# A change to a kernel

A Trainium2 kernel in Tile for eight cores. Each change is traced through the code before it is run; then its result is given, and at the end why.

## The inputs

From the reference program:

~~~python
kernel_name = 'mk_adj_resnorm_d1_adj_r2_177c25'
_drawn_inputs = setup_float32
def setup_float32(seed: int=0):
    np.random.seed(seed)
    _w = jnp.asarray
    def _rec_inputs():
        import jax
        import jax.numpy as jnp
        _gk = jax.random.key(0)
        x = -0.0002928 + 1 * jax.random.normal(jax.random.fold_in(_gk, 1), (4096, 256), jnp.float32)
        _a = jax.random.bernoulli(jax.random.fold_in(_gk, 2), 0.000976562, (4096, 4096))
        _a = jnp.logical_or(_a, jnp.eye(4096, dtype=bool))
        _af = _a.astype(jnp.float32)
        adj = _af
        return (x, adj)
    x, adj = _rec_inputs()
    def _L0_gnn_setup():
        import jax, jax.numpy as jnp
        import numpy as np
        N = 4096
        F_IN = 256
        F_OUT = 256
        DENSITY = 0.01
        key = jax.random.key(0)
        k_x, k_adj, k_w, k_b = jax.random.split(key, 4)
        input_features = jax.random.normal(k_x, (N, F_IN), dtype=jnp.float32)
        adj = (jax.random.uniform(k_adj, (N, N)) < DENSITY).astype(jnp.float32)
        idx = jnp.arange(N)
        adj = adj.at[idx, idx].set(1.0)
        W = jax.random.normal(k_w, (F_IN, F_OUT), dtype=jnp.float32) / np.sqrt(F_IN)
        b = jax.random.normal(k_b, (F_OUT,), dtype=jnp.float32) * 0.01
        return {'input_features': input_features, 'adj': adj, 'W': W, 'b': b}
    _L0_gnn_all = _L0_gnn_setup()
    _L0_gnn_in = {k: v for k, v in _L0_gnn_all.items() if k in ('W', 'b')}
    del _L0_gnn_all
    return {'x': x, 'adj': adj, 'L0_gnn_W': _L0_gnn_in['W'], 'L0_gnn_b': _L0_gnn_in['b']}
def setup_float32(seed=0):
    import zlib
    import numpy as np
    out = dict(_drawn_inputs(seed))
    spreads = {}
    factors = {'L0_gnn_b': 5.607}
    for name, (base, spread) in spreads.items():
        noise = np.random.default_rng([zlib.crc32(name.encode()), seed]).standard_normal(out[name].shape)
        drawn = base * np.exp(spread * noise) if base else spread * noise
        out[name] = jnp.asarray(drawn.astype(out[name].dtype))
    for name, factor in factors.items():
        out[name] = (out[name] * factor).astype(out[name].dtype)
    return out
def setup_inputs():
    return {k: jnp.asarray(v).astype(jnp.bfloat16) for k, v in setup_float32(0).items()}
~~~

## The kernel

This version passes the check below.

~~~python
import contextlib
import ml_dtypes
import numpy as np
import concourse.bass as bass
from concourse import mybir
from concourse.libnrt import (
    PhysicalAddress,
    get_dma_mask_from_physical,
    logical_to_physical_core_id,
)
BF16 = mybir.dt.bfloat16
F32 = mybir.dt.float32
U32 = mybir.dt.uint32
ALU = mybir.AluOpType
ACTF = mybir.ActivationFunctionType
AX = mybir.AxisListType
ENG = mybir.EngineType
N, F = 4096, 256
ROWS = N // 8
XW = 2 * F + 2
YW = F + 2
YP = 384
def input_shard_spec():
    return {"adj": (("hbm", "core_a"), "core_b")}
def _phys(arm, rank):
    return logical_to_physical_core_id(
        arm.logical - arm.logical % 8 + rank, arm.node_id_4, trn_type="TRN2"
    )
def _target(arm, rank):
    phys = _phys(arm, rank)
    pa = PhysicalAddress.from_phys(phys)
    return dict(
        pid=pa.pnc,
        routing_id=pa.rid,
        dma_engine_mask=get_dma_mask_from_physical(arm.pa.phys, phys),
    )
def _incs(arm, rank):
    return bin(get_dma_mask_from_physical(_phys(arm, rank), arm.pa.phys)).count("1")
def _slot(rank):
    return 4 * ((rank // 2) % 2) + 2 * (rank % 2) + rank // 4
PARTS = [(1, 4), (4, 8)]
def _part(slot):
    return [lo <= slot < hi for lo, hi in PARTS].index(True)
def kernel(tc, ins, outs):
    nc = tc.nc
    x, adj = ins["x"], ins["adj"]
    W, b = ins["L0_gnn_W"], ins["L0_gnn_b"]
    out = outs[0]
    cst = np.zeros((128, 256), np.float32)
    msk = np.zeros((128, 6), np.float32)
    cst[:, :128] = np.eye(128)
    for i in range(128):
        for j in range(4):
            cst[32 * j + (i % 64) // 2, 128 + i] = 1.0
        msk[i, 2 * (i // 64) + i % 2] = 1.0
        msk[i, 4 + i % 2] = 1.0
    cst_dram = nc.inline_tensor(cst.astype(ml_dtypes.bfloat16), name="cst_c")
    msk_dram = nc.inline_tensor(msk, name="msk_c")
    km_np = np.zeros((2, 128, 2), np.float32)
    km_np[0, :, 0] = 1.0
    km_np[1, :, 1] = 1.0
    km_dram = nc.inline_tensor(km_np, name="km_c")
    with (
        tc.sbuf_pool(name="sb", bufs=1) as sb,
        tc.sbuf_pool(name="jk", bufs=2) as jk,
        tc.psum_pool(name="ps", bufs=1) as psp,
    ):
        U = [(wh, r, s) for s in range(2) for r in range(2) for wh in range(2)]
        X, B, AT = {}, {}, {}
        for s in range(2):
            X[s] = sb.tile([128, 4, XW], BF16, name=f"X{s}")
        for u in U:
            B[u] = [sb.tile([128, 4, 256], BF16, name="B%d%d%d%d" % (*u, h)) for h in range(2)]
            if u not in U[2:4]:
                AT[u] = sb.tile([128, 4, 256], U32, name="AT%d%d%d" % u)
        ATP = sb.tile([128, 2, 4, 256], U32, name="ATP")
        AT[U[2]], AT[U[3]] = ATP[:, 0], ATP[:, 1]
        def tl(nm, shape, dt=F32):
            return sb.tile(shape, dt, name=nm)
        cs = tl("cs", [128, 256])
        csb = tl("csb", [128, 256], BF16)
        msk_t = tl("msk", [128, 6])
        ident, spread, idb = cs[:, 0:128], cs[:, 128:256], csb[:, 0:128]
        smask, par = msk_t[:, 0:4], msk_t[:, 4:6]
        km = tl("km", [128, 2])
        qsel = tl("qsel", [128, 4], BF16)
        xres = [tl(f"xres{r}", [128, 2, F], BF16) for r in range(2)]
        Wt = tl("Wt", [128, 3, F], BF16)
        wz = tl("wz", [128, 512], BF16)
        eps = tl("eps", [128, 1])
        warm = tl("warm", [128, 1])
        gate = tl("gate", [1, 2])
        pd = tl("pd", [128, 3, 8])
        pd2 = tl("pd2", [128, 2, 2, 8])
        pdT = tl("pdT", [128, 32])
        pdr = tl("pdr", [128, 32])
        pdrT = tl("pdrT", [128, 32])
        pdm = tl("pdm", [128, 2, 4, 4])
        dg0 = tl("dg0", [128, 2])
        dg1 = tl("dg1", [128, 2])
        dg = [dg0, dg1]
        dsb = tl("dsb", [128, 128])
        fold4 = tl("fold4", [128, 4, 256], BF16)
        fold2 = tl("fold2", [128, 2, 256], BF16)
        fold1 = tl("fold1", [128, 256], BF16)
        halves = [tl(f"half{h}", [128, 2, 256], BF16) for h in range(2)]
        dTs = tl("dTs", [16, 128])
        drv = tl("drv", [128, 128])
        epsd = [tl(f"epsd{r}", [128, 2]) for r in range(2)]
        rdeg = [tl(f"rdeg{r}", [128, 2]) for r in range(2)]
        psend = [tl(f"psend{m}", [128, YW], BF16) for m in range(4)]
        prx = [tl(f"prx{m}", [128, YW], BF16) for m in range(4)]
        ybf = [tl(f"ybf{m}", [128, YP], BF16) for m in range(4)]
        gath = [tl(f"gath{m}", [128, 8, F], BF16) for m in range(4)]
        yo = [tl(f"yo{m}", [128, F], BF16)[:] if m < 3 else gath[m][:, 0] for m in range(4)]
        nc.vector.memset(wz[:], 0.0)
        for s in range(2):
            nc.vector.memset(X[s][:, :, 0 : XW : XW - 1], 1.0)
        nc.vector.memset(eps[:], 1e-5)
        nc.vector.memset(qsel[:], 0.0)
        for q in range(4):
            nc.vector.memset(qsel[32 * q : 32 * q + 32, q : q + 1], 1.0)
        nc.vector.memset(dsb[:], 0.0)
        nc.vector.memset(drv[:], 0.0)
        for m in range(4):
            nc.vector.memset(ybf[m][:, YW:YP], 0.0)
        nc.vector.memset(Wt[:, 2, :], 0.0)
        kv = (nc.vector.partition_id() // 2) % 2
        nc.vector.memset(gate[:, bass.ds(kv, 1)], 0.0)
        ctx = contextlib.ExitStack()
        with ctx:
            ctx.enter_context(
                tc.manual_schedule(
                    engines={ENG.PE, ENG.DVE, ENG.Activation, ENG.Pool, ENG.SP}
                )
            )
            rows = adj[:, :].rearrange(
                "(v r h i) (q s w) -> v r s h q i w", v=2, r=2, h=2, i=128, q=4, s=2
            )
            av = {(v, 0): rows[v][0] for v in range(2)}
            def load_a(u, hs=(0, 1)):
                wh, r, s = u
                for h in hs:
                    nc.sync.dma_start(out=B[u][h][:], in_=av[wh, r][s][h])
            def half_x(pid):
                return x[bass.ds(((pid // 2) % 2) * 2048, 2048), :].rearrange(
                    "(q s t c e) f -> s q c t (e f)", q=4, s=2, t=4, c=32, e=2
                )
            def load_xt(s, t, eng, xh):
                eng.dma_start(out=X[s][:, t, 1 : 2 * F + 1], in_=xh[s][:, :, t, :])
            load_a(U[0])
            pa = nc.scalar.partition_id()
            ka = (pa // 2) % 2
            nc.scalar.activation(warm[:], eps[:], ACTF.Abs_reciprocal_sqrt, bias=eps[:, 0:1])
            xa = half_x(pa)
            load_xt(0, 0, nc.scalar, xa)
            load_xt(0, 2, nc.scalar, xa)
            pg = nc.gpsimd.partition_id()
            xg = half_x(pg)
            load_xt(0, 1, nc.gpsimd, xg)
            cc = ctx.enter_context(
                tc.collective(
                    replica_groups=[list(range(8))],
                    shared_outs=[pdr[:], drv[:]] + [t[:] for t in prx + gath],
                    sems=15,
                )
            )
            pid = nc.sync.partition_id()
            nc.sync.dma_start(
                out=km[:],
                in_=km_dram[bass.ds((pid // 2) % 2, 1), :, :].rearrange("o p c -> (o p) c"),
            )
            load_a(U[1])
            xs = half_x(pid)
            load_xt(0, 3, nc.sync, xs)
            k = (pid // 2) % 2
            is0 = pid == 0
            for wh in range(2):
                off = (1 - k) * ROWS if wh == 0 else k * ROWS
                av[wh, 1] = adj[bass.ds(off + 256, 256), :].rearrange(
                    "(h i) (q s w) -> s h q i w", h=2, i=128, q=4, s=2
                )
            load_a(U[2])
            load_a(U[3])
            load_xt(1, 0, nc.sync, xs)
            load_a(U[4], (0,))
            load_xt(1, 1, nc.sync, xs)
            load_xt(1, 2, nc.sync, xs)
            load_xt(1, 3, nc.sync, xs)
            load_a(U[4], (1,))
            load_a(U[5])
            load_a(U[6])
            load_a(U[7])
            for h in range(0, 128, 32):
                nc.sync.dma_start(out=csb[h : h + 32, :], in_=cst_dram[h : h + 32, :])
            nc.sync.dma_start(out=msk_t[:], in_=msk_dram[:, :])
            bv = b[:].rearrange("(o f) -> o f", o=1)
            wv = W[:, :].rearrange("(h p) f -> p h f", p=128)
            nc.sync.dma_start(out=Wt[1:128, 0:2, :], in_=wv[0:127])
            nc.sync.dma_start(out=Wt[0:1, 1:3, :], in_=wv[127:128])
            nc.sync.dma_start(out=Wt[0:1, 0, :], in_=bv)
            nc.sync.dma_start(out=Wt[1:2, 2, :], in_=bv)
            own = (pid % 2) * 2048 + (pid // 4) * 1024 + k * 512
            def load_rows(r):
                nc.gpsimd.memset(xres[r][0:1, :, 0:1], 0.0)
                for m in range(2):
                    nc.sync.dma_start(
                        out=xres[r][:, m, :], in_=x[bass.ds(own + 256 * r + 128 * m, 128), :]
                    )
            accA = [psp.tile([128, 2, 512], F32, name=f"A{m}") for m in range(2)]
            accB = [
                [psp.tile([128, 512], F32, name=f"B{wh}{m}") for m in range(2)] for wh in range(2)
            ]
            dps = accB[1][1][:, 272 : 272 + 8].rearrange("p (q k) -> p q k", k=2)
            started = set()
            def acc(u, m):
                return accA[m][:, u[0], :] if u[1] == 0 else accB[u[0]][m][:]
            def compare(u, h, t=None):
                v = B[u][h][:].rearrange("p g w -> p (g w)")
                if t is not None:
                    v = B[u][h][:, :, 128 * t : 128 * t + 128]
                nc.vector.tensor_scalar(v, v, 0.0, None, op0=ALU.not_equal)
            def transp(u, h, t0=0, t1=4):
                src = B[u][h][:].rearrange("p g w -> p (g w)").bitcast(U32)
                src = src.rearrange("p (g t c) -> p t g c", g=4, t=4)[:, t0:t1]
                dst = AT[u][:, t0:t1, 128 * h : 128 * h + 128]
                nc.vector.transpose(dst.rearrange("p t (a g) -> p t g a", g=4), src)
            def degact(at, i, g=1):
                v = at.rearrange("p g t i -> p (g t i)").bitcast(BF16)
                v = v.rearrange("p (g t i z) -> p t z g i", g=g, t=4, z=2)
                for t in range(4):
                    for z in range(2):
                        junk = jk.tile([128, 2, 256], BF16, name="junk")
                        n = 2 * t + z
                        nc.scalar.activation(
                            junk[:, 0:g], v[:, t, z], ACTF.Copy, accum_out=pd[:, i, n : n + 1]
                        )
            def degpe(u):
                for kk in range(2):
                    for g in range(8):
                        nc.tensor.matmul(
                            dps[:, :, kk],
                            lhsT=B[u][g // 4][:, g % 4, 128 * kk : 128 * kk + 128],
                            rhs=qsel[:],
                            start=False,
                            stop=(u == U[7] and kk == 1 and g == 7),
                            skip_group_check=True,
                        )
            def fold_rows(u):
                a = fold4[:, 0:2, :]
                nc.gpsimd.tensor_tensor(a, B[u][0][:, 0:2, :], B[u][0][:, 2:4, :], op=ALU.add)
                c = fold4[:, 2:4, :]
                nc.gpsimd.tensor_tensor(c, B[u][1][:, 0:2, :], B[u][1][:, 2:4, :], op=ALU.add)
                nc.gpsimd.tensor_tensor(fold2[:], a, c, op=ALU.add)
                nc.gpsimd.tensor_tensor(fold1[:], fold2[:, 0, :], fold2[:, 1, :], op=ALU.add)
            def fold_half(u, h):
                nc.gpsimd.tensor_tensor(
                    halves[h][:], B[u][h][:, 0:2, :], B[u][h][:, 2:4, :], op=ALU.add
                )
            def degpe_half(h, g2=2):
                for kk in range(2):
                    for g in range(g2):
                        nc.tensor.matmul(
                            dps[:, :, kk],
                            lhsT=halves[h][:, g, 128 * kk : 128 * kk + 128],
                            rhs=qsel[:],
                            start=False,
                            stop=False,
                            skip_group_check=True,
                        )
            def degpe_folded():
                for kk in range(2):
                    nc.tensor.matmul(
                        dps[:, :, kk],
                        lhsT=fold1[:, 128 * kk : 128 * kk + 128],
                        rhs=qsel[:],
                        start=False,
                        stop=False,
                        skip_group_check=True,
                    )
            def mains(u, ms=(0, 1), ts=range(4)):
                wh, r, s = u
                for t in ts:
                    lv = AT[u][:, t, :].bitcast(BF16)
                    lv = lv.rearrange("p (m i z) -> p z m i", m=2, z=2)
                    for z in range(2):
                        for m in ms:
                            st = (wh, r, m) not in started
                            started.add((wh, r, m))
                            nc.tensor.matmul(
                                acc(u, m)[:, z : z + F + 1],
                                lhsT=lv[:, z, m],
                                rhs=X[s][:, t, z * (F + 1) : (z + 1) * (F + 1)],
                                start=st,
                                stop=(s == 1 and t == 3 and z == 1),
                                skip_group_check=True,
                            )
            T = {}
            def tile1(nm, shape, dt=F32):
                T[nm] = sb.tile(shape, dt, name=nm)
                return T[nm]
            done = cc.sems[14]
            def p_send(m):
                for arm in tc.SwitchCoreId([ENG.Pool], n=512):
                    sib = arm.logical % 8 ^ 2
                    cc.remote_dma(
                        prx[m][:], psend[m][:], remote_sem=cc.sems[10 + m],
                        local_sem=done, **_target(arm, sib),
                    )
                    cc.wait_inc(cc.sems[10 + m], _incs(arm, sib), acquire=[prx[m][:]])
            def psend_copy(m):
                r, mm = divmod(m, 2)
                if r == 0:
                    src = accA[mm][:, bass.ds(1 - ka, 1), 0:YW].rearrange("p o f -> p (o f)")
                else:
                    src = accB[0][mm][:, 0:YW]
                nc.scalar.copy(psend[m][:], src)
            def deg0_sum():
                nc.vector.tensor_tensor(pd[:, 0], pd[:, 0], pd[:, 2], op=ALU.add)
            def deg0_mask():
                nc.vector.tensor_tensor(
                    pd2[:].rearrange("p v r n -> p v (r n)"),
                    pd[:, 0:2, :].rearrange("p r n -> p (r n)")[:, None, :].to_broadcast([128, 2, 16]),
                    km[:, :, None].to_broadcast([128, 2, 16]),
                    op=ALU.mult,
                )
            def deg0_flip():
                nc.vector.transpose(pdT[:], pd2[:].rearrange("p v r n -> p (v r n)"))
            def deg0_send():
                inc = cc.remote_dma_broadcast_einops(
                    pdr[:], pdT[:], remote_sem=cc.sems[0], rearrange="R (S n) c -> S (R n) c",
                    local_sem=done,
                )
                cc.wait_inc(cc.sems[0], inc, acquire=[pdr[:]])
            def deg0_fold():
                nc.vector.transpose(pdrT[:], pdr[:])
            def deg0_spread():
                nc.tensor.matmul(
                    T["d0"][:, 0:32], lhsT=spread, rhs=pdrT[:], start=True, stop=True,
                    skip_group_check=True,
                )
            def deg0_pick():
                nc.vector.tensor_tensor(
                    pdm[:],
                    T["d0"][:, 0:32].rearrange("p (a m n) -> p m a n", a=4, m=2),
                    smask[:, None, None, :].to_broadcast([128, 2, 4, 4]),
                    op=ALU.mult,
                )
            def deg0_total():
                nc.vector.reduce_sum(dg0[:], pdm[:].rearrange("p m a n -> p m (a n)"), axis=AX.X)
            def recip(r):
                nc.vector.reciprocal(rdeg[r][:], dg[r][:])
            def scaled_eps(r):
                nc.vector.scalar_tensor_tensor(
                    epsd[r][:], dg[r][:], 1e-5, dg[r][:], op0=ALU.mult, op1=ALU.mult
                )
            def deg1_pack():
                nc.vector.tensor_tensor(
                    dsb[:, 0:16].rearrange("p (q v k) -> p q v k", q=4, v=2),
                    dps[:, :, None, :].to_broadcast([128, 4, 2, 2]),
                    km[:, None, :, None].to_broadcast([128, 4, 2, 2]),
                    op=ALU.mult,
                )
            def deg1_flip():
                nc.tensor.transpose(T["d0"][:, 256:384], dsb[:], ident)
            def deg1_copy():
                nc.scalar.copy(dTs[:], T["d0"][0:16, 256:384])
            def deg1_send():
                inc = cc.remote_dma_broadcast_einops(
                    drv[0:16, :], dTs[:], remote_sem=cc.sems[1], rearrange="R (S n) c -> S (R n) c",
                    local_sem=done,
                )
                cc.wait_inc(cc.sems[1], inc, acquire=[drv[0:16, :]])
            def deg1_sum():
                nc.tensor.matmul(
                    T["d0"][:, 384:386], lhsT=drv[:], rhs=par, start=True, stop=True,
                    skip_group_check=True,
                )
            def deg1_total():
                nc.vector.tensor_copy(dg1[:], T["d0"][:, 384:386])
            def yadd(m):
                r, mm = divmod(m, 2)
                if r == 0:
                    src = accA[mm][:, bass.ds(kv, 1), 0:YW].rearrange("p o f -> p (o f)")
                else:
                    src = accB[1][mm][:, 0:YW]
                nc.vector.tensor_tensor(ybf[m][:, 0:YW], src, prx[m][:], op=ALU.add)
            def pacc(m):
                nc.tensor.matmul(
                    accB[1][m - 2][:, 0:YW], lhsT=idb, rhs=prx[m][:],
                    start=False, stop=True, skip_group_check=True,
                )
            def evict(m):
                nc.scalar.copy(ybf[m][:, 0:YW], accB[1][m - 2][:, 0:YW])
            def flip(m):
                t3 = A2[m % 2][:, 0, 0 : YP // 2].bitcast(BF16)
                for h in range(3):
                    nc.tensor.transpose(
                        t3[:, 128 * h : 128 * h + 128],
                        ybf[m][:, 128 * h : 128 * h + 128],
                        idb,
                    )
                T[f"t{m}"] = t3
            def flip_copy(m, lo=0, hi=YP, eng=None):
                if f"yT{m}" not in T:
                    tile1(f"yT{m}", [128, YP], BF16)
                (eng or nc.scalar.copy)(T[f"yT{m}"][:, lo:hi], T[f"t{m}"][:, lo:hi])
            def unload(m):
                nc.scalar.copy(tile1(f"us{m}", [128, F])[:], T[f"u{m}"])
            def zt(m):
                if m < 2:
                    return A2[m][:, 1, 0:F]
                return T["d0"][:, 0:F] if m == 2 else T["z3"][:, 0:F]
            def scaled_x(m):
                r, mm = divmod(m, 2)
                nc.scalar.activation(
                    tile1(f"xd{m}", [128, F], BF16)[:], xres[m // 2][:, m % 2, :], ACTF.Copy,
                    scale=dg[r][:, mm : mm + 1],
                )
            def add_x(m):
                nc.tensor.matmul(
                    zt(m), lhsT=idb, rhs=T[f"xd{m}"][:], start=True, stop=False,
                    skip_group_check=True,
                )
                T[f"u{m}"] = zt(m)
                T[f"b{m}"] = epsd[m // 2][:, m % 2 : m % 2 + 1]
            def wmul(m):
                for h in range(3):
                    nc.tensor.matmul(
                        zt(m),
                        lhsT=T[f"yT{m}"][:, 128 * h : 128 * h + 128],
                        rhs=Wt[:, h, :],
                        start=(h == 0 and f"u{m}" not in T),
                        stop=(h == 2),
                        skip_group_check=True,
                    )
            def resid(m):
                T[f"u{m}"] = tl(f"u{m}", [128, F])[:]
                T[f"b{m}"] = eps[:, 0:1]
                nc.vector.scalar_tensor_tensor(
                    T[f"u{m}"],
                    zt(m),
                    rdeg[m // 2][:, m % 2 : m % 2 + 1],
                    xres[m // 2][:, m % 2, :],
                    op0=ALU.mult,
                    op1=ALU.add,
                )
            def stats(m):
                nc.vector.bn_stats(tile1(f"st{m}", [128, 6])[:], T[f"u{m}"])
            def aggr(m):
                nc.vector.bn_aggr(tile1(f"mv{m}", [128, 2])[:], T[f"st{m}"][:])
            def rsqrt(m):
                nc.scalar.activation(
                    tile1(f"sd{m}", [128, 1])[:], T[f"mv{m}"][:, 1:2], ACTF.Abs_reciprocal_sqrt,
                    bias=T[f"b{m}"],
                )
            def norm(m):
                nc.vector.tensor_scalar(
                    yo[m],
                    T[f"us{m}"][:] if f"us{m}" in T else T[f"u{m}"],
                    T[f"mv{m}"][:, 0:1],
                    T[f"sd{m}"][:, 0:1],
                    op0=ALU.subtract,
                    op1=ALU.mult,
                )
            def sends():
                for arm in tc.SwitchCoreId([ENG.Pool], n=512):
                    rank = arm.logical % 8
                    tgt = _target(arm, rank ^ 2)
                    tot = 4 * bin(tgt["dma_engine_mask"]).count("1")
                    tot += 2 * nc.gpsimd.remote_dma_broadcast_local_sem_inc
                    srcs = [pdT[:], dTs[:]] + [t[:] for t in psend]
                    if rank == 0:
                        cc.wait_entry_barrier(synchronizes=[t[:, 1:8] for t in gath])
                        for m in range(4):
                            for i, (lo, hi) in enumerate(PARTS):
                                n = sum(_incs(arm, o) for o in range(1, 8) if lo <= _slot(o) < hi)
                                cc.wait_inc(
                                    cc.sems[2 + 2 * m + i], n, acquire=[gath[m][:, lo:hi]]
                                )
                    else:
                        tgt = _target(arm, 0)
                        for m in range(4):
                            cc.remote_dma(
                                gath[m][:, _slot(rank)],
                                yo[m],
                                remote_sem=cc.sems[2 + 2 * m + _part(_slot(rank))],
                                local_sem=done,
                                **tgt,
                            )
                        tot += 4 * bin(tgt["dma_engine_mask"]).count("1")
                        srcs += yo
                    cc.wait_inc(done, tot, acquire_for_writing=srcs, block_collective=True)
            ov = out[:, :].rearrange("(b m p) f -> m p b f", b=8, m=4)
            for _ in range(8):
                nc.tensor.matmul(
                    accB[1][1][:],
                    lhsT=wz[:, 0:128],
                    rhs=wz[:],
                    start=True,
                    stop=True,
                    skip_group_check=True,
                )
            H = [(u, h) for u in U for h in range(2)]
            def step(n):
                if n:
                    compare(*H[n])
                    transp(*H[n - 1], 2, 4)
                transp(*H[n], 0, 2)
            compare(*H[0])
            transp(*H[0], 0, 2)
            transp(*H[0], 2, 4)
            compare(*H[1])
            transp(*H[1], 0, 2)
            transp(*H[1], 2, 4)
            for t in range(2):
                for m in range(2):
                    mains(U[0], (m,), ts=[t])
            compare(*H[2])
            transp(*H[2], 0, 2)
            transp(*H[2], 2, 4)
            compare(*H[3])
            transp(*H[3], 0, 2)
            for n in range(4, 9):
                step(n)
            mains(U[0], ts=[2])
            mains(U[1], (0,), ts=[0, 1, 2])
            mains(U[0], ts=[3])
            mains(U[1], (0,), ts=[3])
            mains(U[1], (1,))
            for u in U[2:4]:
                for h in range(2):
                    mains(u, (h,))
            for i in range(2):
                degact(AT[U[i]][:, None, :, :], i)
            degact(ATP[:], 2, 2)
            transp(*H[8], 2, 4)
            compare(*H[9])
            transp(*H[9], 0, 2)
            compare(*H[10])
            transp(*H[9], 2, 4)
            compare(*H[11])
            mains(U[4], (0,))
            mains(U[4], (1,))
            fold_rows(U[4])
            transp(*H[10])
            transp(*H[11])
            degpe(U[5])
            mains(U[5], (0,))
            compare(U[6], 0)
            fold_half(U[6], 0)
            mains(U[5], (1,), ts=[0])
            transp(U[6], 0)
            mains(U[5], (1,), ts=[1])
            deg0_sum()
            compare(U[6], 1)
            mains(U[5], (1,), ts=[2])
            deg0_mask()
            psend_copy(0)
            p_send(0)
            mains(U[5], (1,), ts=[3])
            compare(U[7], 1)
            deg0_flip()
            compare(U[7], 0)
            psend_copy(1)
            degpe_folded()
            degpe_half(0)
            mains(U[6], (0,), ts=[0, 1, 2])
            transp(U[6], 1)
            mains(U[6], (0,), ts=[3])
            deg0_send()
            degpe(U[7])
            nc.scalar.copy(cs[:], csb[:])
            yadd(0)
            p_send(1)
            load_rows(0)
            fold_half(U[6], 1)
            psend_copy(2)
            T["d0"] = psp.tile([128, 512], F32, name="B00")[:]
            deg0_fold()
            mains(U[6], (1,), ts=[0])
            yadd(1)
            transp(U[7], 0)
            A2 = [psp.tile([128, 2, 512], F32, name=f"A{m}") for m in range(2)]
            flip(0)
            deg0_spread()
            degpe_half(1)
            deg0_pick()
            mains(U[6], (1,), ts=[1])
            deg1_pack()
            flip(1)
            flip_copy(0)
            mains(U[6], (1,), ts=[2])
            deg1_flip()
            deg0_total()
            flip_copy(1)
            recip(0)
            transp(U[7], 1)
            deg1_copy()
            p_send(2)
            load_rows(1)
            wmul(0)
            wmul(1)
            resid(0)
            deg1_send()
            resid(1)
            mains(U[7], (0,), ts=[0, 1])
            mains(U[6], (1,), ts=[3])
            stats(0)
            mains(U[7], (0,), ts=[2, 3])
            stats(1)
            deg1_sum()
            psend_copy(3)
            T["z3"] = psp.tile([128, 512], F32, name="B01")[:]
            mains(U[7], (1,), ts=[0])
            aggr(0)
            rsqrt(0)
            aggr(1)
            yadd(2)
            deg1_total()
            mains(U[7], (1,), ts=[1])
            flip(2)
            rsqrt(1)
            scaled_x(2)
            mains(U[7], (1,), ts=[2])
            p_send(3)
            norm(0)
            mains(U[7], (1,), ts=[3])
            add_x(2)
            flip_copy(2)
            wmul(2)
            norm(1)
            yadd(3)
            scaled_x(3)
            scaled_eps(1)
            stats(2)
            aggr(2)
            flip(3)
            flip_copy(3)
            add_x(3)
            wmul(3)
            rsqrt(2)
            norm(2)
            stats(3)
            aggr(3)
            rsqrt(3)
            norm(3)
            sends()
            def store(m, i):
                if i is None:
                    nc.sync.dma_start(out=ov[m][:, 0], in_=yo[m], cond=is0)
                    return
                lo, hi = PARTS[i]
                if i == 0 and m == 3:
                    lo = 0
                b = 2 * (lo % 4) + lo // 4
                nc.sync.dma_start(
                    out=ov[m][:, b : b + 2 * (hi - lo) - 1 : 2], in_=gath[m][:, lo:hi], cond=is0
                )
            for m, i in (
                (0, None), (1, None), (0, 0), (1, 0), (0, 1),
                (2, None), (1, 1), (2, 0), (2, 1), (3, 0), (3, 1),
            ):
                store(m, i)
~~~

## The check

Each version is built for the chip and then run in the instruction-level simulator with its race detector on. The run must end, and the outputs must be finite and agree with the reference within bounds. A version can fail by a data race, a semaphore race, a deadlock, NaN or inf, wrong values, a read of memory that it has not written, or a refusal by the build. The simulator fills memory that was never written with NaN and refuses most reads of bytes that still belong to an earlier tile. Tile gives a tile its slot at its first write; tiles of one tag take their slots in the order in which the code first writes them, while other ready work may be reordered; a deadlock over slots is found when the kernel is built.

## Change 1, to the kernel above

~~~diff
--- before.py
+++ after.py
@@ -38,9 +38,9 @@
     return bin(get_dma_mask_from_physical(_phys(arm, rank), arm.pa.phys)).count("1")
 def _slot(rank):
     return 4 * ((rank // 2) % 2) + 2 * (rank % 2) + rank // 4
-PARTS = [(1, 4), (4, 8)]
-def _part(slot):
-    return [lo <= slot < hi for lo, hi in PARTS].index(True)
+PARTS = 3 * [[(1, 4), (4, 8)]] + [[(1, 4), (4, 7), (7, 8)]]
+def _part(m, slot):
+    return [lo <= slot < hi for lo, hi in PARTS[m]].index(True)
 def kernel(tc, ins, outs):
     nc = tc.nc
     x, adj = ins["x"], ins["adj"]
@@ -162,7 +162,7 @@
                 tc.collective(
                     replica_groups=[list(range(8))],
                     shared_outs=[pdr[:], drv[:]] + [t[:] for t in prx + gath],
-                    sems=15,
+                    sems=16,
                 )
             )
             pid = nc.sync.partition_id()
@@ -191,8 +191,8 @@
             load_a(U[5])
             load_a(U[6])
             load_a(U[7])
-            for h in range(0, 128, 32):
-                nc.sync.dma_start(out=csb[h : h + 32, :], in_=cst_dram[h : h + 32, :])
+            for h in ((0, 32), (32, 64), (64, 128)):
+                nc.sync.dma_start(out=csb[h[0] : h[1], :], in_=cst_dram[h[0] : h[1], :])
             nc.sync.dma_start(out=msk_t[:], in_=msk_dram[:, :])
             bv = b[:].rearrange("(o f) -> o f", o=1)
             wv = W[:, :].rearrange("(h p) f -> p h f", p=128)
@@ -299,15 +299,15 @@
             def tile1(nm, shape, dt=F32):
                 T[nm] = sb.tile(shape, dt, name=nm)
                 return T[nm]
-            done = cc.sems[14]
+            done = cc.sems[15]
             def p_send(m):
                 for arm in tc.SwitchCoreId([ENG.Pool], n=512):
                     sib = arm.logical % 8 ^ 2
                     cc.remote_dma(
-                        prx[m][:], psend[m][:], remote_sem=cc.sems[10 + m],
+                        prx[m][:], psend[m][:], remote_sem=cc.sems[11 + m],
                         local_sem=done, **_target(arm, sib),
                     )
-                    cc.wait_inc(cc.sems[10 + m], _incs(arm, sib), acquire=[prx[m][:]])
+                    cc.wait_inc(cc.sems[11 + m], _incs(arm, sib), acquire=[prx[m][:]])
             def psend_copy(m):
                 r, mm = divmod(m, 2)
                 if r == 0:
@@ -473,7 +473,7 @@
                     if rank == 0:
                         cc.wait_entry_barrier(synchronizes=[t[:, 1:8] for t in gath])
                         for m in range(4):
-                            for i, (lo, hi) in enumerate(PARTS):
+                            for i, (lo, hi) in enumerate(PARTS[m]):
                                 n = sum(_incs(arm, o) for o in range(1, 8) if lo <= _slot(o) < hi)
                                 cc.wait_inc(
                                     cc.sems[2 + 2 * m + i], n, acquire=[gath[m][:, lo:hi]]
@@ -484,7 +484,7 @@
                             cc.remote_dma(
                                 gath[m][:, _slot(rank)],
                                 yo[m],
-                                remote_sem=cc.sems[2 + 2 * m + _part(_slot(rank))],
+                                remote_sem=cc.sems[2 + 2 * m + _part(m, _slot(rank))],
                                 local_sem=done,
                                 **tgt,
                             )
@@ -650,7 +650,7 @@
                 if i is None:
                     nc.sync.dma_start(out=ov[m][:, 0], in_=yo[m], cond=is0)
                     return
-                lo, hi = PARTS[i]
+                lo, hi = PARTS[m][i]
                 if i == 0 and m == 3:
                     lo = 0
                 b = 2 * (lo % 4) + lo // 4
@@ -659,6 +659,6 @@
                 )
             for m, i in (
                 (0, None), (1, None), (0, 0), (1, 0), (0, 1),
-                (2, None), (1, 1), (2, 0), (2, 1), (3, 0), (3, 1),
+                (2, None), (1, 1), (2, 0), (2, 1), (3, 0), (3, 1), (3, 2),
             ):
                 store(m, i)
~~~

### Trace

1. The diff, in order.
- `PARTS` becomes a list per m. m = 0..2 keep `(1,4),(4,8)`; m = 3 gets `(1,4),(4,7),(7,8)`. `_part` takes m as well.
- `sems=15` becomes `sems=16`.
- The `csb` load goes from four 32-row DMAs to three, over rows 0:32, 32:64 and 64:128.
- `done` moves from `cc.sems[14]` to `cc.sems[15]`.
- `p_send` uses `cc.sems[11 + m]` in its remote write and in its wait.
- Rank 0's waits in `sends` enumerate `PARTS[m]`. The senders use `_part(m, _slot(rank))`.
- `store` reads `PARTS[m][i]`, and the store list gains `(3, 2)`.

2. Slots by hand, from `4 * ((rank // 2) % 2) + 2 * (rank % 2) + rank // 4`: rank 0→0, 1→2, 2→4, 3→6, 4→1, 5→3, 6→5, 7→7. This is one-to-one. For m = 3, ranks 4, 1 and 5 (slots 1, 2, 3) are part 0; ranks 2, 6 and 3 (slots 4, 5, 6) are part 1; rank 7 is part 2. Every sender falls in exactly one interval, so `.index(True)` always finds a value. Rank 0 has slot 0, in no interval, but it takes the `if rank == 0` branch and never calls `_part`.

3. Does any semaphore now carry two meanings? `deg0_send` uses 0 and `deg1_send` uses 1. `2 + 2 * m + i` gives 2,3 for m = 0; 4,5 for m = 1; 6,7 for m = 2; and 8,9,10 for m = 3. Index 10 used to belong to `p_send(0)`. That one now uses 11, with 12, 13 and 14 for m = 1..3. `done` is 15. All sixteen indices 0..15 are used once and the highest is inside `sems=16`. Had the base stayed at 10, rank 7's last send would have shared a semaphore with the sibling exchange; `remote_sem=cc.sems[11 + m]` together with `cc.wait_inc(cc.sems[11 + m], ...)` rules that out, since both sides moved.

4. Counts on rank 0. The wait adds `n = sum(_incs(arm, o) for o in range(1, 8) if lo <= _slot(o) < hi)`. For semaphore 9 this covers ranks 2, 3 and 6; for semaphore 10 only rank 7. The senders choose the semaphore by the same intervals, so the writers of 9 are exactly ranks 2, 3 and 6 and the only writer of 10 is rank 7. The Trainium skill's DMA page says that only the full increment means the data has landed, and that transfers sharing a semaphore can fill each other's count. Here each wait asks for the sum over all sharers, and no later send reuses the semaphore. An early completion cannot satisfy it.

5. Sender totals on `done`. `tot` counts four sibling sends, two broadcasts and, for a nonzero rank, four sends to rank 0. The number of sends did not change; only the remote semaphore of some did. All `local_sem=done` uses take the name `done`, now index 15, and the last `cc.wait_inc(done, tot, ...)` waits on that same object. The totals agree.

6. Does the Pool wait order form a cycle? Rank 0 waits on 2 through 10 in turn after its own `p_send` waits. Each other rank issues its four sends without waiting for any of rank 0's waits on 2 through 10, and then waits on `done`. Rank 7's m = 3 send takes its data from its own `norm(3)`. The additional wait on 10 is therefore fed by a send that rank 0's waits on 2 through 10 do not hold back.

7. Store shapes and output blocks. A rank's rows start at `own`, which is block 4*(pid%2) + 2*(pid//4) + k; with slot s this is 2*(s%4) + s//4, the formula for `b`.
- (3,0): lo is set to 0, hi = 4, b = 0, slice 0:7:2 gives blocks 0, 2, 4, 6, four against `gath[3][:, 0:4]`.
- (3,1): lo = 4, hi = 7, b = 1, slice 1:6:2 gives 1, 3, 5, three against slots 4:7.
- (3,2): lo = 7, hi = 8, b = 2*3 + 1 = 7, slice 7:8:2 gives 7, one against slot 7.
- (0,1), a middle trip: b = 1, slice 1:8:2 gives 1, 3, 5, 7 against 4:8, as before.

For m = 3 the union is all eight blocks, each once. The upper bound 8 is inside `b=8`.

8. Is the new store ordered behind rank 7's data? Its source is `gath[3][:, 7:8]`, and the wait on semaphore 10 carries `acquire=[gath[m][:, lo:hi]]` with lo, hi = 7, 8. The SP store thus has that Pool wait as writer of exactly its bytes. `(3,1)` reads 4:7 and is covered by the wait on 9. The entry barrier still `synchronizes` `t[:, 1:8]`, which includes slot 7. Slot 0 of `gath[3]` is `yo[3]`, written by `norm(3)` and read by (3,0), whose acquire is 1:4; that read depends on `norm(3)` through the tile.

9. The `csb` load. Rows 0:32, 32:64 and 64:128 cover 128 with no overlap, and both sides have the same rows. `h` is left as the tuple `(64, 128)` after the loop. Does a later line read it by closure? `load_a`, `wmul`, `flip`, `transp` and `compare` bind their own `h` as loop variable or parameter, `H` is a comprehension, and `for h in range(2)` rebinds it before `mains(u, (h,))`. None reads the leftover. `nc.scalar.copy(cs[:], csb[:])` and the reads of `idb` touch all 128 rows and depend on all three DMAs. The 64-row piece is a plain bf16 copy from SP; the Trainium skill's figures on ports concern its speed, not legality.

10. Resources. The Trainium skill gives 256 hardware semaphores per core, of which some are reserved; one more is small against that. Whether the collective helper has a lower limit of its own is not printed. No tile, tag or PSUM bank changes.

11. Weighing: the riskiest new access is `store(3, 2)` reading slot 7 of `gath[3]`. The wait on semaphore 10 with its acquire of 7:8, fed by rank 7 alone, closes it. The renumbering is consistent at every use and the output blocks are covered once. No fault is found, and the version is expected to pass.

Verdict before the run: it passes the check (chance of passing: 92 in 100).

### Result

The version passed the check.

## Why change 1 passed

A near version failed with a semaphore race:

~~~text
concourse.bass_interp.WorkerRaceCondition: Worker process crashed during simulation: 6 (exit code 1)
Worker 6 raised bass_rust.SemaphoreRace: DVE (I-16196) waits for semaphore $111 collective_10_88 >= 16, which can be met by core 7 (I-464) (incremented it to 16) and also by core 7 (I-2594) (incremented it to 48): on hardware the wait may pass after either.
~~~

From that version to this one (the hunks that bear on the fault; 6 others are left out):

~~~diff
--- before.py
+++ after.py
@@ -163,5 +163,5 @@
                     replica_groups=[list(range(8))],
                     shared_outs=[pdr[:], drv[:]] + [t[:] for t in prx + gath],
-                    sems=12,
+                    sems=16,
                 )
             )
@@ -300,13 +300,13 @@
                 T[nm] = sb.tile(shape, dt, name=nm)
                 return T[nm]
-            done = cc.sems[11]
+            done = cc.sems[15]
             def p_send(m):
                 for arm in tc.SwitchCoreId([ENG.Pool], n=512):
                     sib = arm.logical % 8 ^ 2
                     cc.remote_dma(
-                        prx[m][:], psend[m][:], remote_sem=cc.sems[10],
+                        prx[m][:], psend[m][:], remote_sem=cc.sems[11 + m],
                         local_sem=done, **_target(arm, sib),
                     )
-                    cc.wait_inc(cc.sems[10], _incs(arm, sib), acquire=[prx[m][:]])
+                    cc.wait_inc(cc.sems[11 + m], _incs(arm, sib), acquire=[prx[m][:]])
             def psend_copy(m):
                 r, mm = divmod(m, 2)
~~~

The easiest place to break was the sibling exchange. Splitting the last gather gives m = 3 a third part, so `cc.sems[2 + 2 * m + i]` now reaches index 10, which `p_send(0)` used before. The change moves both sides of that exchange to `cc.sems[11 + m]` (11 to 14) and `done` to `cc.sems[15]`, under `sems=16`. Every purpose keeps its own slot.

The near version shows what separate slots prevent. There all four `p_send` calls raise and announce `cc.sems[10]`. A DVE instruction, likely `yadd(0)`, waits for 16, and the message names two increments from one core that can meet it, to 16 and to 48. The second is likely a later `p_send`. Nothing orders that later increment after the receiver's first wait or after the increment that the wait counted, and the detector reports a remote increment that is ordered after neither. The rule follows from the message: a wait must not be satisfiable by a later send's increment that nothing orders after it or after the increments that it counted. With one semaphore per m, the count for `prx[m]` comes from a single send.

The gather slots 2 to 9 have three or four senders each, but each wait demands the sum over all of them, and none sends twice to one slot. Slot 10 has rank 7 alone, and `acquire=[gath[m][:, lo:hi]]` ties its wait to `store(3, 2)`.

On a chip. No chip run of this version is shown, and a pass in the simulator leaves that open.

The trace in hindsight. The forecast was right. Step 3, the index recount, decided it; steps 4 and 7 support it, and their numbers recount correctly. Two steps misdescribe the waits. Step 6, "Rank 0 waits on 2 through 10 in turn after its own `p_send` waits": `cc.wait_inc` by default executes nothing; only the `block_collective=True` one on `done` runs on Pool. Step 8, "has that Pool wait as writer of exactly its bytes": no Pool wait exists there; the SP store itself waits for the count through `acquire`. Step 10 left open an unprinted limit of the collective helper; the pass shows that 16 slots are accepted.

To carry over. When a collective's semaphore slots are renumbered to make room for another part, list every index with its senders and waits, and check that repeated sends between the same two cores do not share a slot whose smaller count an earlier wait needs, unless the later increment is ordered after that wait or after the increments that it counted.
